# Expert-layer tail: last six row tiles moved from the vector engine to ScalarE and TensorE, with an earlier gated combine on the vector engine

A Trainium2 kernel in raw Bass, reviewed for correctness before it was run.

## The reference

~~~python
import numpy as np
import jax
import jax.numpy as jnp
def _softmax(x, axis=-1):
    return jax.nn.softmax(x, axis=axis)
def _gelu(x):
    return jax.nn.gelu(x, approximate=True)
def _silu(x):
    return jax.nn.silu(x)
def _sigmoid(x):
    return jax.nn.sigmoid(x)
def _layernorm(x, axis=-1, eps=1e-05):
    m = jnp.mean(x, axis=axis, keepdims=True)
    v = jnp.var(x, axis=axis, keepdims=True)
    return (x - m) / jnp.sqrt(v + eps)
def _scatter_add(tgt, idx, src, axis=0):
    return tgt.at[idx].add(src)
def _segment_sum(src, seg, n):
    return jax.ops.segment_sum(src, seg, n)
kernel_name = 'mk_vit_tower_d1_tok_img768_r4_a4e7ed'
def setup_inputs(seed: int=0):
    np.random.seed(seed)
    _w = jnp.asarray
    def _rec_inputs():
        import jax
        import jax.numpy as jnp
        _rk = jax.random.key(seed)
        x = -0.000596345 + 1.00056 * jax.random.normal(jax.random.fold_in(_rk, 1), (16, 3, 64, 64), jnp.float32)
        return x
    x = _rec_inputs()
    def _L0_tok_setup():
        import jax, jax.numpy as jnp
        import numpy as np
        B = 16
        IMG = 64
        CH = 3
        EMBED = 64
        GP = 16
        PRE = [1, 2, 4]
        N_LEVELS = 3
        FUSED = EMBED * N_LEVELS
        def hilbert_flat_indices(n):
            t = np.arange(n * n, dtype=np.int64)
            x = np.zeros(n * n, dtype=np.int64)
            y = np.zeros(n * n, dtype=np.int64)
            s = 1
            while s < n:
                rx = 1 & t // 2
                ry = 1 & (t ^ rx)
                swap = ry == 0
                flip = swap & (rx == 1)
                x = np.where(flip, s - 1 - x, x)
                y = np.where(flip, s - 1 - y, y)
                x2 = np.where(swap, y, x)
                y2 = np.where(swap, x, y)
                x, y = (x2, y2)
                x = x + s * rx
                y = y + s * ry
                t = t // 4
                s *= 2
            return y * n + x
        def _level(x, idx, W, b, p, gp):
            Bsz, C, H, _ = x.shape
            h = H // p
            t = x.reshape(Bsz, C, h, p, h, p).transpose(0, 2, 4, 3, 5, 1).reshape(Bsz, h * h, p * p * C)
            t = t[:, idx]
            t = t.reshape(Bsz, h * h // gp, gp * p * p * C)
            return t @ W.T + b
        def _interp_linear(x, n_out):
            L = x.shape[1]
            pos = (jnp.arange(n_out, dtype=jnp.float32) + 0.5) * (L / n_out) - 0.5
            pos = jnp.clip(pos, 0.0, L - 1)
            i0 = jnp.floor(pos).astype(jnp.int32)
            i1 = jnp.minimum(i0 + 1, L - 1)
            w = (pos - i0).astype(x.dtype)
            return x[:, i0] * (1.0 - w)[None, :, None] + x[:, i1] * w[None, :, None]
        key = jax.random.key(seed)
        ks = jax.random.split(key, 9)
        inp = {'x': jax.random.normal(ks[0], (B, CH, IMG, IMG), jnp.float32)}
        for i, p in enumerate(PRE):
            din = CH * p * p * GP
            inp[f'W{i}'] = jax.random.normal(ks[1 + 2 * i], (EMBED, din), jnp.float32) * din ** (-0.5)
            inp[f'b{i}'] = jax.random.normal(ks[2 + 2 * i], (EMBED,), jnp.float32) * 0.02
        inp['Wf'] = jax.random.normal(ks[7], (FUSED, FUSED), jnp.float32) * FUSED ** (-0.5)
        inp['bf'] = jax.random.normal(ks[8], (FUSED,), jnp.float32) * 0.02
        for i, p in enumerate(PRE):
            inp[f'idx{i}'] = jnp.asarray(hilbert_flat_indices(IMG // p), jnp.int32)
        return inp
    _L0_tok_all = _L0_tok_setup()
    _L0_tok_in = {k: v for k, v in _L0_tok_all.items() if k in ('W0', 'b0', 'W1', 'b1', 'W2', 'b2', 'Wf', 'bf', 'idx0', 'idx1', 'idx2')}
    del _L0_tok_all
    def _L0_attn_setup():
        import jax, jax.numpy as jnp
        import numpy as np
        EMBED = 192
        HEADS = 12
        HEAD_DIM = EMBED // HEADS
        LN_EPS = 1e-05
        key = jax.random.key(seed)
        k1, k2, k3 = jax.random.split(key, 3)
        B, T = (2, 1024)
        x = jax.random.normal(k1, (B, T, EMBED), dtype=jnp.float32)
        w_qkv = jax.random.normal(k2, (EMBED, 3 * EMBED), dtype=jnp.float32) * EMBED ** (-0.5)
        w_out = jax.random.normal(k3, (EMBED, EMBED), dtype=jnp.float32) * EMBED ** (-0.5)
        b_out = jnp.zeros((EMBED,), dtype=jnp.float32)
        ln_g = jnp.ones((EMBED,), dtype=jnp.float32)
        ln_b = jnp.zeros((EMBED,), dtype=jnp.float32)
        return {'x': x, 'w_qkv': w_qkv, 'w_out': w_out, 'b_out': b_out, 'ln_g': ln_g, 'ln_b': ln_b}
    _L0_attn_all = _L0_attn_setup()
    _L0_attn_in = {k: v for k, v in _L0_attn_all.items() if k in ('w_qkv', 'w_out', 'b_out', 'ln_g', 'ln_b')}
    del _L0_attn_all
    def _L0_ffn_setup():
        import jax, jax.numpy as jnp
        import numpy as np
        D_MODEL = 192
        N_EXPERTS = 16
        TOP_K = 2
        D_FF = 4 * D_MODEL
        B, L = (4, 512)
        key = jax.random.key(seed)
        ks = jax.random.split(key, 6)
        s_in = 1.0 / np.sqrt(D_MODEL)
        s_ff = 1.0 / np.sqrt(D_FF)
        x = jax.random.normal(ks[0], (B, L, D_MODEL), dtype=jnp.float32)
        Wr = jax.random.uniform(ks[1], (N_EXPERTS, D_MODEL), jnp.float32, -s_in, s_in)
        W1 = jax.random.uniform(ks[2], (N_EXPERTS, D_MODEL, D_FF), jnp.float32, -s_in, s_in)
        b1 = jax.random.uniform(ks[3], (N_EXPERTS, D_FF), jnp.float32, -s_in, s_in)
        W2 = jax.random.uniform(ks[4], (N_EXPERTS, D_FF, D_MODEL), jnp.float32, -s_ff, s_ff)
        b2 = jax.random.uniform(ks[5], (N_EXPERTS, D_MODEL), jnp.float32, -s_ff, s_ff)
        return {'x': x, 'Wr': Wr, 'W1': W1, 'b1': b1, 'W2': W2, 'b2': b2}
    _L0_ffn_all = _L0_ffn_setup()
    _L0_ffn_in = {k: v for k, v in _L0_ffn_all.items() if k in ('Wr', 'W1', 'b1', 'W2', 'b2')}
    del _L0_ffn_all
    return {'x': x, 'L0_tok_W0': _L0_tok_in['W0'], 'L0_tok_b0': _L0_tok_in['b0'], 'L0_tok_W1': _L0_tok_in['W1'], 'L0_tok_b1': _L0_tok_in['b1'], 'L0_tok_W2': _L0_tok_in['W2'], 'L0_tok_b2': _L0_tok_in['b2'], 'L0_tok_Wf': _L0_tok_in['Wf'], 'L0_tok_bf': _L0_tok_in['bf'], 'L0_tok_idx0': _L0_tok_in['idx0'], 'L0_tok_idx1': _L0_tok_in['idx1'], 'L0_tok_idx2': _L0_tok_in['idx2'], 'L0_attn_w_qkv': _L0_attn_in['w_qkv'], 'L0_attn_w_out': _L0_attn_in['w_out'], 'L0_attn_b_out': _L0_attn_in['b_out'], 'L0_attn_ln_g': _L0_attn_in['ln_g'], 'L0_attn_ln_b': _L0_attn_in['ln_b'], 'L0_ffn_Wr': _L0_ffn_in['Wr'], 'L0_ffn_W1': _L0_ffn_in['W1'], 'L0_ffn_b1': _L0_ffn_in['b1'], 'L0_ffn_W2': _L0_ffn_in['W2'], 'L0_ffn_b2': _L0_ffn_in['b2']}
def reference(x, L0_tok_W0, L0_tok_b0, L0_tok_W1, L0_tok_b1, L0_tok_W2, L0_tok_b2, L0_tok_Wf, L0_tok_bf, L0_tok_idx0, L0_tok_idx1, L0_tok_idx2, L0_attn_w_qkv, L0_attn_w_out, L0_attn_b_out, L0_attn_ln_g, L0_attn_ln_b, L0_ffn_Wr, L0_ffn_W1, L0_ffn_b1, L0_ffn_W2, L0_ffn_b2):
    import jax
    import jax.numpy as jnp
    def _L0_tok_ref(x, W0, b0, W1, b1, W2, b2, Wf, bf, idx0, idx1, idx2):
        import jax, jax.numpy as jnp
        import numpy as np
        B = 16
        IMG = 64
        CH = 3
        EMBED = 64
        GP = 16
        PRE = [1, 2, 4]
        N_LEVELS = 3
        FUSED = EMBED * N_LEVELS
        def hilbert_flat_indices(n):
            t = np.arange(n * n, dtype=np.int64)
            x = np.zeros(n * n, dtype=np.int64)
            y = np.zeros(n * n, dtype=np.int64)
            s = 1
            while s < n:
                rx = 1 & t // 2
                ry = 1 & (t ^ rx)
                swap = ry == 0
                flip = swap & (rx == 1)
                x = np.where(flip, s - 1 - x, x)
                y = np.where(flip, s - 1 - y, y)
                x2 = np.where(swap, y, x)
                y2 = np.where(swap, x, y)
                x, y = (x2, y2)
                x = x + s * rx
                y = y + s * ry
                t = t // 4
                s *= 2
            return y * n + x
        def _level(x, idx, W, b, p, gp):
            Bsz, C, H, _ = x.shape
            h = H // p
            t = x.reshape(Bsz, C, h, p, h, p).transpose(0, 2, 4, 3, 5, 1).reshape(Bsz, h * h, p * p * C)
            t = t[:, idx]
            t = t.reshape(Bsz, h * h // gp, gp * p * p * C)
            return t @ W.T + b
        def _interp_linear(x, n_out):
            L = x.shape[1]
            pos = (jnp.arange(n_out, dtype=jnp.float32) + 0.5) * (L / n_out) - 0.5
            pos = jnp.clip(pos, 0.0, L - 1)
            i0 = jnp.floor(pos).astype(jnp.int32)
            i1 = jnp.minimum(i0 + 1, L - 1)
            w = (pos - i0).astype(x.dtype)
            return x[:, i0] * (1.0 - w)[None, :, None] + x[:, i1] * w[None, :, None]
        Ws = [(idx0, W0, b0, PRE[0]), (idx1, W1, b1, PRE[1]), (idx2, W2, b2, PRE[2])]
        outs = [_level(x, idx, W, b, p, GP) for idx, W, b, p in Ws]
        n_tokens = outs[0].shape[1]
        outs = [outs[0]] + [_interp_linear(o, n_tokens) for o in outs[1:]]
        y = jnp.concatenate(outs, axis=-1)
        return y @ Wf.T + bf
    def _L0_attn_ref(x, w_qkv, w_out, b_out, ln_g, ln_b):
        import jax, jax.numpy as jnp
        import numpy as np
        EMBED = 192
        HEADS = 12
        HEAD_DIM = EMBED // HEADS
        LN_EPS = 1e-05
        B, T, E = x.shape
        qkv = jnp.einsum('bte,ef->btf', x, w_qkv)
        q, k, v = jnp.split(qkv, 3, axis=-1)
        def split_heads(t):
            return t.reshape(B, T, HEADS, HEAD_DIM).transpose(0, 2, 1, 3)
        q, k, v = map(split_heads, (q, k, v))
        scores = jnp.einsum('bhtd,bhsd->bhts', q, k) / jnp.sqrt(jnp.float32(HEAD_DIM))
        attn = jax.nn.softmax(scores, axis=-1)
        out = jnp.einsum('bhts,bhsd->bhtd', attn, v)
        out = out.transpose(0, 2, 1, 3).reshape(B, T, E)
        y = jnp.einsum('bte,ef->btf', out, w_out) + b_out
        mu = jnp.mean(y, axis=-1, keepdims=True)
        var = jnp.var(y, axis=-1, keepdims=True)
        y = (y - mu) * jax.lax.rsqrt(var + LN_EPS) * ln_g + ln_b
        return y
    def _L0_ffn_ref(x, Wr, W1, b1, W2, b2):
        import jax, jax.numpy as jnp
        import numpy as np
        D_MODEL = 192
        N_EXPERTS = 16
        TOP_K = 2
        D_FF = 4 * D_MODEL
        B, L = (4, 512)
        logits = jnp.einsum('bld,ed->ble', x, Wr)
        probs = jax.nn.softmax(logits, axis=-1)
        top_p, top_idx = jax.lax.top_k(probs, TOP_K)
        gating = jnp.sum(jax.nn.one_hot(top_idx, N_EXPERTS, dtype=probs.dtype) * top_p[..., None], axis=-2)
        gate_e = jnp.moveaxis(gating, -1, 0)
        def step(y, params):
            W1e, b1e, W2e, b2e, ge = params
            h = jax.nn.gelu(jnp.einsum('bld,df->blf', x, W1e) + b1e, approximate=False)
            out = jnp.einsum('blf,fd->bld', h, W2e) + b2e
            return (y + ge[..., None] * out, None)
        y0 = jnp.zeros_like(x)
        y, _ = jax.lax.scan(step, y0, (W1, b1, W2, b2, gate_e))
        return x + y
    h = _L0_tok_ref(x, L0_tok_W0, L0_tok_b0, L0_tok_W1, L0_tok_b1, L0_tok_W2, L0_tok_b2, L0_tok_Wf, L0_tok_bf, L0_tok_idx0, L0_tok_idx1, L0_tok_idx2)
    h = h + _L0_attn_ref(_layernorm(h, axis=-1), L0_attn_w_qkv, L0_attn_w_out, L0_attn_b_out, L0_attn_ln_g, L0_attn_ln_b)
    h = h + _L0_ffn_ref(_layernorm(h, axis=-1), L0_ffn_Wr, L0_ffn_W1, L0_ffn_b1, L0_ffn_W2, L0_ffn_b2)
    return h
_drawn_inputs = setup_inputs
def setup_inputs(seed=0):
    import zlib
    import numpy as np
    out = dict(_drawn_inputs(seed))
    spreads = {'L0_attn_b_out': (0.0, 0.1), 'L0_attn_ln_g': (1.0, 0.2), 'L0_attn_ln_b': (0.0, 0.1)}
    factors = {'L0_ffn_Wr': 3.468,
     'L0_ffn_W1': 3.513,
     'L0_ffn_b1': 8.0,
     'L0_ffn_W2': 3.254,
     'L0_ffn_b2': 8.0}
    for name, (base, spread) in spreads.items():
        noise = np.random.default_rng([zlib.crc32(name.encode()), seed]).standard_normal(out[name].shape)
        drawn = base * np.exp(spread * noise) if base else spread * noise
        out[name] = jnp.asarray(drawn.astype(out[name].dtype))
    for name, factor in factors.items():
        out[name] = (out[name] * factor).astype(out[name].dtype)
    return out
~~~

## The kernel before

This version passed the check below.

Parts that the change does not touch are left out, as marked.

~~~python
import concourse.bass as bass
from concourse import mybir
from contextlib import ExitStack
def vit_tower(nc, x0, x1, x2, w0t, w1t, w2t, b012, wft, bf, idx0, idx1, idx2, w_qkv, w_out, b_out, ln_g, ln_b,
              wrt, ew1, eb1, ew2, eb2, c_ident, c_tri, c_interp1, c_interp2, c_iota, out):
    fp32, bf16, i32, u32 = mybir.dt.float32, mybir.dt.bfloat16, mybir.dt.int32, mybir.dt.uint32
    ALU, ACT, AX = mybir.AluOpType, mybir.ActivationFunctionType, mybir.AxisListType
    ds = bass.ds
    P = 128
    B, T, E = out.shape
    TT = T // P
    NT = B * TT
    GP = 16
    C0, C1, C2 = (a.shape[1] // B for a in (x0, x1, x2))
    T1, T2 = idx1.shape[0] // GP, idx2.shape[0] // GP
    EM = w0t.shape[1]
    KH = E // 2
    HD, HEADS = 16, E // 16
    U, HU = 4, HEADS // 4
    HH = HEADS // 2
    G, GU = HEADS // 4, 4
    TURN, READY = (1, 0, 3, 2), (2, 4, 4)
    NPART = 3
    QPART, KPART = (0, 1, 2, 0, 1, 0), (0, 0, 0, 1, 1, 2)
    KS = len(QPART) * HD
    KM = KS + NPART
    X0, X1, X2 = GP * C0, GP * C1, GP * C2
    QC = 2 * E // P
    STAGE = (slice(0, 2), slice(2, QC))
    RUNS = {0: ((0, 0, P), (1, 0, E - P), (1, E - P, P)), 1: ((2, 0, P),)}
    NX1, NX2 = X1 // KH, X2 // P
    G1, B2 = GP // NX1, P // T2
    assert X0 + T2 + T1 == P
    NE, _, FF = ew1.shape
    FC = FF // P
    TOPK = 2
    PAIRS = TOPK * NT
    NTILE = PAIRS + NE - 1
    SEEN = 11
    NEARLY = 15
    assert TOPK * TT * SEEN - (NE - 1) >= NEARLY and NEARLY % 3 == 0
    NREST = NTILE - NEARLY
    NLANE, BY3, SHIFT = NREST // 4, 171, 9
    assert all(n * BY3 >> SHIFT == n // 3 for n in range(P))
    SEG = P + NT * P
    RW, PR = E + 16, 16
    OFF = 2 * NT * P + P + 2 * P * PR
    EPS = 1e-5
    SCALE = 1.0 / HD ** 0.5
    slot_d = nc.dram_tensor("slot_rows", (NE * SEG + P * PR, RW), fp32).ap()
    g1_d = nc.dram_tensor("level1_patches", (idx1.shape[0], x1.shape[1]), fp32).ap()
    g2_d = nc.dram_tensor("level2_patches", (idx2.shape[0], x2.shape[1]), fp32).ap()
    o2_d = nc.dram_tensor("level2_rows", (B * T2, E), fp32).ap()
    qk_d = nc.dram_tensor("qk_parts", (2, 2, NPART, E, T), bf16).ap()
    RT, HC, NK = P // 2, FC // 2, 2 * E // P
    assert NK * RT == E and NK == 3
    NW = 3
    NTOK, FIRST = NT * P, NT * P + P
    bias_d = nc.dram_tensor("expert_biases", (NE, P, FC + E), fp32).ap()
    pair_d = nc.dram_tensor("pair_rows", (2 * OFF, E), fp32).ap()
    ctx = ExitStack()
    with ctx:
        def sb(name, shape, dt=fp32):
            return ctx.enter_context(nc.sbuf_tensor(name, shape, dt))
        def ps(name, shape):
            return ctx.enter_context(nc.psum_tensor(name, shape, fp32))
        def sem(name):
            return ctx.enter_context(nc.semaphore(name))
        ident = sb("ident", [P, P])
        ident16 = sb("ident16", [P, P], bf16)
        tri = sb("tri", [P, P])
# ... lines 72 to 152 left out
        LIVE = 2 * T + TT * (2 * NE + 16 + TOPK) + TT * NE // 2 + TOPK * TT * (2 * NE + 1)
# ... lines 154 to 195 left out
        PAD = NE // 2
# ... lines 197 to 212 left out
        NB = 4
# ... lines 214 to 233 left out
        r_diag = late([P, 3, P])
        rowi = late([P, NTILE], i32)
        offm = late([P, NTILE])
        tab = late([P, NTILE], i32)
        r_new = late([P, NTILE], i32)
        t_dst = late([P, NTILE], i32)
        seen_g = late([P, NE])
        seen_le = late([P, NEARLY, NE])
        seen_st = late([P, NEARLY, NE])
        seen_s = late([P, NEARLY])
        under_q0 = carve(shared, N_QK1 + N_X2 - LIVE)
        w1h = [under_q0([P, NK, FF // 2]) for w in range(NW)]
        w2b = [under_q0([P, FC, E]) for w in range(NW)]
        bias = [under_q0([P, FC + E]) for w in range(NW)]
        CT, NC = 4, NT // 4
        over_q1 = carve(shared, n_shared)
        over_q1([P, N_QK1 + N_X2])
        part = [over_q1([P, CT, E]) for c in range(12)]
        part += [v[p][:, :, :, :].rearrange("p t h d -> p (t h d)").rearrange("p (t e) -> p t e", e=E) for p in range(2)]
        part += [xr[p][:, :, :, :].rearrange("p t k c -> p (t k c)")[:, 0:CT * E].rearrange("p (t e) -> p t e", e=E)
                 for p in range(2)]
        pair = [part[0:NC], part[NC:2 * NC]]
        BK = ps("BK", [P, 8, 512])
        S, ST, M0, M1 = BK[:, 0:HU, :], BK[:, HU:2 * HU, :], BK[:, 6, :], BK[:, 7, :]
        def own_bank(n, which):
            return which == 1 and isinstance(n, int) and n == 0
        H = [[BK[:, b + c // HC, c % HC * P:(c % HC + 1) * P] for c in range(FC)] for b in (0, 6, 4)]
        LO, HI = slice(0, RT), slice(RT, P)
        XT = BK[:, 2:4, 0:P].rearrange("p h (s t) -> p h s t", s=2)
        Y = [BK[:, 4 + h, 0:E] for h in range(2)]
        def hidden(t):
            if t < NEARLY:
                return H[2 if t == 1 else 0]
            return H[(t - NEARLY + 1) % 2]
        names = ("ld_const ld_idx0 ld_idx1 ld_idx2 ga0 ga1 ga2 dve_init pool_init act_xs "
                 "pe_xT pe_h pe_x1T pe_q pe_k pe_v pe_s pe_nmT pe_st pe_pv "
                 "pe_oT pe_onT pe_yat pe_x2T pe_lg act_xT act_x1T act_q act_k act_nmT act_exp "
                 "act_oT act_onT act_x2T dve_max pool_nmp pool_nm dve_on dve_rden act_h dve_st1 dve_mv1 dve_x1 dve_q dve_k pool_q3 pool_k3 act_q2 act_k2 act_v "
                 "act_yb dve_st2 dve_mv2 dve_yn dve_st3 dve_mv3 dve_x2 dve_lg dve_pick dve_ls dve_cnt dve_pr dve_adr act_ex pe_rk act_xc dve_ln pool_vid st_id0 st_id1 pool_rs1 pool_rs2 pool_rs3 "
                 "pe_wT act_wT pe_wf act_wf dve_wf dve_g1 dve_b pe_x2T_ act_x2T_ pe_o2 dve_o2 st_o2 ld_x2 ld_o2 pe_x1T_ act_x1T_ pe_o1 act_o1 st_g2 st_g1 ld_g1 st_qA0 st_qA1 st_qB0 st_qB1 ld_qk0 ld_qk1 ld_mx0 ld_mx1 pool_var1 pool_var2 pool_var3 pool_ln pool_h2 pool_r "
                 "r_dve r_diagd pe_row pe_tot r_tab r_early "
                 "m_x0 m_x1 m_x2 m_x3 m_wa0 m_wa1 m_wa2 m_wb0 m_wb1 m_wb2 m_f0 m_f1 m_f2 m_f3 m_tr m_xT m_s1 m_gelu m_s2 m_y "
                 "m_sc0 m_sc1 m_sc2 m_sc3 ld_p0 ld_p1 ld_p2 ld_p3 ld_p4 ld_p5 ld_p6 ld_p7 c_first c_out c_gated "
                 "out_done dve_lane st_bias m_b0 m_b1 m_b2 r_hot").split()
        s = {n: sem(n) for n in names}
        N_QK = 16 * (NPART + len(KPART))
        n_const = 16 * 20
        block = ctx.enter_context(nc.Block())
        LAST, DEFER = B - 1, 3
        def over_images(eng, step, low, high, first, drain=None):
            def present(i):
                return lambda d: 0 <= i + d < B
            def everywhere(d):
                return True
            for i in range(-high, first):
                step(i, i % 2, present(i))
            with eng.Fori(1, B // 2 - 2) as k:
                step(2 * k + first - 2, first % 2, everywhere)
                step(2 * k + first - 1, 1 - first % 2, everywhere)
            for i in range(first + B - 6, LAST if drain else B - low):
                step(i, i % 2, present(i))
            if drain:
                drain()
        def apart(eng):
            eng.wait_ge(s["ld_const"], n_const)
        def half(i, p):
            return (i - p) // 2
        def wait_prev(eng, which, count):
            if not (isinstance(count, int) and count <= 0):
                eng.wait_ge(which, count)
        def moe_loads(sp):
# ... lines 305 to 307 left out
            def rows(t):
                at = sp.value_load(rowi[0:1, t:t + 1], min_val=0, max_val=NE * SEG + P * PR - P)
                if t == 0:
                    for p in range(2):
                        sp.wait_ge(s[f"st_id{p}"], 16 * TOPK * TT * ((SEEN + 1 - p) // 2) + 16)
                wait_prev(sp, s["m_xT"], t - NB + 1)
                sp.dma_start(xt[t % NB][:, :], slot_d[ds(at, P), :]).then_inc(s[f"m_x{t % NB}"], 16)
            def chosen(t):
                e = sp.value_load(tab[0:1, t:t + 1], min_val=0, max_val=NE - 1)
                new = sp.value_load(r_new[0:1, t:t + 1], min_val=0, max_val=1) if t >= NW else None
                return e, new
            def first(t, e, new):
                w = t % NW
                wait_prev(sp, s["m_s1"], t - NW + 1)
                for h in range(2):
                    sp.dma_start(w1h[w][h * RT:(h + 1) * RT, :, :],
                                 ew1[ds(e, 1), :, h * (FF // 2):(h + 1) * (FF // 2)].rearrange("a (k r) f -> r (a k) f", r=RT),
                                 cond=new) \
                        .then_inc(s[f"m_wa{w}"], 16)
            def biases(t, e, new):
                w = t % NW
                wait_prev(sp, s["m_y"], t - NW + 1)
                sp.dma_start(bias[w][:, :], bias_d[ds(e, 1), :, :].rearrange("a p n -> p (a n)"), cond=new) \
                    .then_inc(s[f"m_b{w}"], 16)
            def second(t, e, new):
                w = t % NW
                wait_prev(sp, s["m_s2"], t - NW + 1)
                sp.dma_start(w2b[w][:, :, :], ew2[ds(e, 1), :, :].rearrange("a (c p) d -> p (a c) d", p=P),
                             cond=new) \
                    .then_inc(s[f"m_wb{w}"], 16)
            one = chosen(0)
            first(0, *one)
            rows(0)
            rows(1)
            two = chosen(1)
            first(1, *two)
            biases(0, *one)
            rows(2)
            three = chosen(2)
            first(2, *three)
            biases(1, *two)
            biases(2, *three)
            rows(3)
            second(0, *one)
            second(1, *two)
            second(2, *three)
            before = None
            for t in range(NW, NTILE):
                if t == NEARLY:
                    biases(t - 1, *before)
                    second(t - 1, *before)
                    sp.wait_ge(s["r_tab"], 1)
                now = chosen(t)
                first(t, *now)
                if NW < t != NEARLY:
                    biases(t - 1, *before)
                    second(t - 1, *before)
                before = now
            biases(NTILE - 1, *before)
            second(NTILE - 1, *before)
            sp.wait_ge(s["r_hot"], 1)
            counts = [sp.value_load(r_tr[2][0:1, m:m + 1], min_val=16 * (PAIRS // NB), max_val=16 * (NTILE // NB + 1))
                      for m in range(NB)]
            for m in range(NB):
                sp.wait_ge(s[f"m_sc{NB - 1 - m}"], counts[m])
            for c in range(NC):
                for k, row in ((0, 0), (1, FIRST)):
                    sp.dma_start(pair[k][c], pair_d[row:row + NTOK, :].rearrange("(p t) e -> p t e", t=NT)
                                 [:, c * CT:(c + 1) * CT, :]).then_inc(s[f"ld_p{c}"], 16)
            for c in range(NC):
                sp.wait_ge(s["c_out"], c + 1)
                sp.dma_start(out.rearrange("b (t p) e -> p (b t) e", p=P)[:, c * CT:(c + 1) * CT, :],
                             hr[:, c * CT:(c + 1) * CT, :]).then_inc(s["out_done"], 16)
            sp.wait_ge(s["out_done"], 16 * NC)
            for b in range(NB):
                sp.wait_ge(s[f"m_sc{b}"], 16 * ((NTILE - b + NB - 1) // NB))
        def early_total(pe):
            nc.tensor.matmul(M0[:, TT * (E + NE):TT * (E + NE) + NE], ones16[:, :], cum[:, SEEN % 2, 0, :], start=True, stop=True) \
                .then_inc(s["pe_tot"], 1)
        def total(pe):
            pe.wait_ge(s["dve_cnt"], B)
            nc.tensor.matmul(M1[:, 0:NE], ones16[:, :], cum[:, B % 2, 0, :], start=True, stop=True).then_inc(s["pe_tot"], 1)
        def table_rows(pe):
            pe.wait_ge(s["r_diagd"], 3)
            nc.tensor.matmul(M1[:, 0:3 * P], ones[:, :], r_diag[:, :, :].rearrange("p k t -> p (k t)"),
                             start=True, stop=True).then_inc(s["pe_row"], 1)
        def t_rows(pe, t):
            r = t % NB
            if t < NEARLY:
                pe.wait_ge(s[f"m_x{r}"], 16 * (t // NB) + 16)
            else:
                pe.wait_ge(s[f"m_f{r}"], 16 * ((t - NEARLY) // NB) + 16)
            wait_prev(pe, s["m_xT"], t)
            for f in range(2):
                for h, k in enumerate((LO, HI)):
                    last = nc.tensor.matmul(XT[:, h, f, :], xt[r][k, f * RT:f * RT + P], ident[k, k],
                                            start=True, stop=True, is_transpose=True)
            last.then_inc(s["m_tr"], 1)
        def t_up(pe, t):
            p, w = t % 2, t % NW
            pe.wait_ge(s["m_xT"], t + 1)
            pe.wait_ge(s[f"m_wa{w}"], 32 * (t // NW) + 32)
            if t == NEARLY:
                pe.wait_ge(s["r_tab"], 1)
            wait_prev(pe, s["m_gelu"], t if 2 < t < NEARLY else t - 1)
            for c in range(HC):
                for k in range(NK):
                    for h, rows in enumerate((LO, HI)):
                        last = nc.tensor.matmul(hidden(t)[h * HC + c], w1h[w][rows, (k + h) % NK, c * P:(c + 1) * P],
                                                xtT[p][rows, k, :], start=(c == 0 and k == 0), stop=(k == NK - 1),
                                                skip_group_check=True)
            last.then_inc(s["m_s1"], 1)
        def t_down(pe, t):
            p, w = t % 2, t % NW
            pe.wait_ge(s["m_gelu"], 2 if t == 0 else t + 1)
            pe.wait_ge(s[f"m_wb{w}"], 16 * (t // NW) + 16)
            wait_prev(pe, s["m_y"], t)
            for c in range(FC):
                for h, rows in enumerate((LO, HI)):
                    last = nc.tensor.matmul(Y[h], hT[p][rows, c * P:(c + 1) * P], w2b[w][rows, c, :],
                                            start=(c == 0), stop=(c == FC - 1))
            last.then_inc(s["m_s2"], 1)
        def moe_tensor(pe):
            for t in range(NEARLY, NTILE):
                t_up(pe, t)
                if t + 1 < NTILE:
                    t_rows(pe, t + 1)
                t_down(pe, t - 1)
            t_down(pe, NTILE - 1)
        def early_rows(act, t):
            at = act.value_load(rowi[0:1, t:t + 1], min_val=0, max_val=NE * SEG + P * PR - P)
            act.wait_ge(s["m_xT"], t - NB + 1)
            nc.scalar.dma_start(xt[t % NB][:, :], slot_d[ds(at, P), :]).then_inc(s[f"m_x{t % NB}"], 16)
        def t_gelu(act, t):
            p = t % 2
            w = t % NW
            act.wait_ge(s[f"m_b{w}"], 16 * (t // NW) + 16)
            act.wait_ge(s["m_s1"], t + 1)
            wait_prev(act, s["m_s2"], t - 1)
            for c in range(FC):
                last = nc.scalar.activation(hT[p][:, c * P:(c + 1) * P], hidden(t)[c], ACT.Gelu, bias=bias[w][:, c:c + 1])
            last.then_inc(s["m_gelu"], 1)
        def moe_scalar(act):
            for t in range(NEARLY, NTILE):
                t_gelu(act, t)
                if t == NEARLY + NREST // 2:
                    act.wait_ge(s["dve_ls"], B)
                    own = ex[:, NT - DEFER * TT:NT, :]
                    nc.scalar.activation(own, own, ACT.Exp).then_inc(s["act_ex"], 1)
                    nc.scalar.activation(warm[:, :], epsc[:, 0:1], ACT.Gelu)
            act.wait_ge(s["r_hot"], 2)
            for c in range(NC):
                act.wait_ge(s[f"ld_p{c}"], 32)
                for t in range(CT):
                    last = nc.scalar.activation(pair[1][c][:, t, :], pair[1][c][:, t, :], ACT.Copy,
                                                scale=r_gate[1][:, c * CT + t:c * CT + t + 1])
                last.then_inc(s["c_gated"], 1)
        done = [0]
        def then(dve, ins):
            done[0] += 1
            ins.then_inc(s["r_dve"], 1)
            dve.wait_ge(s["r_dve"], done[0])
        def running(dve, first, a, b):
            V = nc.vector
            c, sh = first, 1
            for d in (a, b, a, b):
                then(dve, V.tensor_tensor(d[:, PAD:], c[:, PAD:], c[:, PAD - sh:PAD + NE - sh], ALU.add))
                c, sh = d, 2 * sh
            assert sh == NE == 2 * PAD
        def early_counts(dve):
            dve.wait_ge(s["pe_tot"], 1)
            nc.vector.tensor_scalar(seen_i[:, PAD:], M0[:, TT * (E + NE):TT * (E + NE) + NE], float(-P), None, ALU.add) \
                .then_inc(s["r_early"], 1)
        every = run_f[1][:, PAD:].unsqueeze(1).to_broadcast([P, NEARLY, NE])
        def early_ends(dve):
            V = nc.vector
            dve.wait_ge(s["r_early"], 1)
            then(dve, V.tensor_scalar(seen_i[:, PAD:], seen_i[:, PAD:], P.bit_length() - 1, None, ALU.arith_shift_right))
            running(dve, seen_i, *run_f)
        def early_entries(dve):
            V = nc.vector
            V.tensor_scalar(seen_g[:, :], seen_i[:, PAD:], float(-P), float(SEG), ALU.mult, ALU.add)
            then(dve, V.tensor_tensor(seen_le[:, :, :], every, early_place[:, :].unsqueeze(2).to_broadcast([P, NEARLY, NE]),
                                      ALU.is_le))
            V.tensor_tensor(seen_st[:, :, :], seen_le[:, :, :], seen_g[:, :].unsqueeze(1).to_broadcast([P, NEARLY, NE]),
                            ALU.mult)
            then(dve, V.tensor_reduce(r_tfs[:, 0:NEARLY], seen_le[:, :, :], AX.X, ALU.add))
        def early_lists(dve):
            V = nc.vector
            then(dve, V.tensor_reduce(seen_s[:, :], seen_st[:, :, :], AX.X, ALU.add))
            V.tensor_tensor(r_new[:, NW:NEARLY], r_tfs[:, NW:NEARLY], r_tfs[:, 0:NEARLY - NW], ALU.not_equal)
            V.tensor_scalar(tab[:, 0:NEARLY], r_tfs[:, 0:NEARLY], 0.0, None, ALU.add)
            V.tensor_tensor(rowi[:, 0:NEARLY], early_base[:, :], seen_s[:, :], ALU.add).then_inc(s["r_early"], 1)
        def early_taken(dve):
            V = nc.vector
# ... lines 503 to 505 left out
        def table_ends(dve):
            V = nc.vector
# ... lines 508 to 514 left out
        def table_places(dve):
            V = nc.vector
# ... lines 517 to 524 left out
            then(dve, V.scalar_tensor_tensor(r_x4[:, 0:1], place_of[:, :], r_s[:, 0:1], r_d[:, :], ALU.subtract, ALU.add))
            V.tensor_scalar(r_x4[:, 1:2], r_x4[:, 0:1], float(P), float(P), ALU.mult, ALU.add)
            then(dve, V.tensor_reduce(r_t[:, :], r_oh[:, :], AX.X, ALU.add))
            then(dve, V.tensor_tensor(r_t[:, :], r_t[:, :], r_x4[:, 1:2], ALU.min))
            V.tensor_tensor(r_x4[:, 2:3], r_x4[:, 1:2], r_t[:, :], ALU.subtract)
            V.scalar_tensor_tensor(r_x4[:, 3:4], r_e[:, :], float(SEG), r_t[:, :], ALU.mult, ALU.add)
            then(dve, V.tensor_scalar(r_e[:, :], r_e[:, :], float(NE - 1), None, ALU.min))
            V.tensor_scalar(r_diag[:, 0, :], ident[:, :], r_e[:, 0:1], None, ALU.mult).then_inc(s["r_diagd"], 1)
            V.tensor_scalar(r_diag[:, 1, :], ident[:, :], r_x4[:, 3:4], None, ALU.mult).then_inc(s["r_diagd"], 1)
            V.tensor_scalar(r_diag[:, 2, :], ident[:, :], r_x4[:, 2:3], None, ALU.mult).then_inc(s["r_diagd"], 1)
        def table_lists(dve):
            V = nc.vector
            dve.wait_ge(s["pe_row"], 1)
            r_tf, r_at, r_dup = (M1[:, k * P:k * P + NREST] for k in range(3))
            V.tensor_copy(rowi[:, NEARLY:NTILE], r_at)
            V.tensor_copy(r_tfs[:, NEARLY:NTILE], r_tf)
            then(dve, V.tensor_copy(tab[:, NEARLY:NTILE], r_tf))
            V.tensor_tensor(r_new[:, NEARLY:NTILE], r_tfs[:, NEARLY:NTILE], r_tfs[:, NEARLY - NW:NTILE - NW], ALU.not_equal) \
                .then_inc(s["r_tab"], 1)
            V.tensor_scalar(offm[:, NEARLY:NTILE], r_dup, pid[:, 0:1], float(OFF), ALU.is_gt, ALU.mult)
        def t_across(dve, t):
            V = nc.vector
            p = t % 2
            dve.wait_ge(s["m_tr"], t + 1)
            if t < NEARLY:
                V.tensor_copy(t_dst[:, t:t + 1], xt[t % NB][:, E:E + 1])
            else:
                V.tensor_tensor(t_dst[:, t:t + 1], xt[t % NB][:, E:E + 1], offm[:, t:t + 1], ALU.add)
            wait_prev(dve, s["m_s1"], t - 1)
            V.tensor_copy(xtT[p][:, 0:2, :].rearrange("p s (h t) -> p s h t", h=2),
                          XT[:, :, :, :].rearrange("p h s t -> p s h t"))
            V.tensor_copy(xtT[p][LO, 2, :].rearrange("p (h t) -> p h t", h=2), XT[HI, :, 1, :])
            V.tensor_copy(xtT[p][HI, 2, :].rearrange("p (h t) -> p h t", h=2), XT[LO, :, 0, :]) \
                .then_inc(s["m_xT"], 1)
        def t_biased(dve, t):
            V = nc.vector
            w, r = t % NW, t % NB
            dve.wait_ge(s["m_s2"], t + 1)
            wait_prev(dve, s[f"m_sc{r}"], 16 * (t // NB))
            then(dve, V.tensor_tensor(ysum[r][:, :], Y[0], bias[w][:, FC:FC + E], ALU.add))
            V.tensor_tensor(ysum[r][:, :], Y[1], ysum[r][:, :], ALU.add).then_inc(s["m_y"], 1)
        def moe_vector(dve):
            V = nc.vector
            for t in range(NEARLY - 2, NTILE):
                t_biased(dve, t)
                if t + 3 < NTILE:
                    t_across(dve, t + 3)
                if t == NEARLY + 4:
                    then(dve, V.tensor_scalar(r_tr[0][:, :], iota[:, 0:NB], ends[:, NE - 1:NE], float(NEARLY), ALU.add, ALU.add))
                    then(dve, V.tensor_scalar(r_tr[1][:, :], r_tr[0][:, :], 2, None, ALU.arith_shift_right))
                    then(dve, V.tensor_copy(r_trf[:, :], r_tr[1][:, :]))
                    V.tensor_scalar(r_tr[2][:, :], r_trf[:, :], 16.0, None, ALU.mult).then_inc(s["r_hot"], 1)
                if t == NEARLY + NREST // 2 + 2:
                    dve.wait_ge(s["act_ex"], B - DEFER + 1)
                    then(dve, V.tensor_reduce(r_sum[:, :], ex[:, :, 0:NE], AX.X, ALU.add))
                if t == NEARLY + NREST // 2 + 3:
                    then(dve, V.reciprocal(r_gate[0], r_sum[:, :]))
                    V.tensor_tensor(r_gate[1], ex[:, :, NE + 1], r_gate[0], ALU.mult).then_inc(s["r_hot"], 1)
            dve.wait_ge(s["pool_r"], B)
            for c in range(NC):
                dve.wait_ge(s[f"ld_p{c}"], 32)
                for t in range(c * CT, (c + 1) * CT):
                    last = V.scalar_tensor_tensor(hr[:, t, :], pair[0][c][:, t - c * CT, :], r_gate[0][:, t:t + 1],
                                                  hr[:, t, :], ALU.mult, ALU.add)
                last.then_inc(s["c_first"], 1)
                h = hr[:, c * CT:(c + 1) * CT, :]
                dve.wait_ge(s["c_gated"], c + 1)
                dve.wait_ge(s["c_first"], c + 1)
                V.tensor_tensor(h, h, pair[1][c], ALU.add).then_inc(s["c_out"], 1)
        def t_place(pool, t):
            pool.wait_ge(s["m_y"], t + 1)
            nc.gpsimd.indirect_dma_start(pair_d, bass.IndirectOffsetOnAxis(t_dst[:, t:t + 1], 0),
                                         ysum[t % NB][:, :], None).then_inc(s[f"m_sc{t % NB}"], 16)
        def t_fetch(pool, t):
            if t == NEARLY:
                pool.wait_ge(s["r_tab"], 1)
                for p in range(2):
                    pool.wait_ge(s[f"st_id{p}"], 16 * TOPK * TT * B // 2 + 16)
            pool.wait_ge(s["m_xT"], t - NB + 1)
            at = pool.value_load(rowi[0:1, t:t + 1], min_val=0, max_val=NE * SEG + P * PR - P)
            nc.gpsimd.dma_start(xt[t % NB][:, :], slot_d[ds(at, P), :]).then_inc(s[f"m_f{t % NB}"], 16)
        def moe_gpsimd(pool):
            for t in range(NEARLY - 5, NTILE):
                if t + 5 < NTILE:
                    t_fetch(pool, t + 5)
                t_place(pool, t)
        @block.sync
        def _(sp):
            sp.dma_start(i0[:, :, :], idx0.rearrange("(c p g) -> p c g", c=TT, g=GP)).then_inc(s["ld_idx0"], 16)
            sp.dma_start(i2[:, :], idx2.rearrange("(p c) -> p c", p=P)).then_inc(s["ld_idx2"], 16)
            sp.dma_start(i1[:, :], idx1.rearrange("(p c) -> p c", p=P)).then_inc(s["ld_idx1"], 16)
            consts = [
                (ident[:, :], c_ident), (tri[:, :], c_tri), (iota[:, :], c_iota),
                (w0s[:, :], w0t),
                (w1s[:, :, :], w1t.rearrange("(c p) e -> p c e", p=KH)),
# ... lines 620 to 697 left out
        def _(pe):
# ... lines 699 to 868 left out
            def b_rank(j, p):
# ... lines 870 to 872 left out
                nc.tensor.matmul(M0[:, f], ones16[:, :], cum[:, p, :, :].rearrange("p t e -> p (t e)"),
                                 start=False, stop=True).then_inc(s["pe_rk"], 1)
            def step(i, p, on):
                q = 1 - p
# ... lines 877 to 1069 left out
        def _(act):
            act.wait_ge(s["ld_const"], n_const)
            def copies():
                act.wait_ge(s["pe_wT"], 1)
                nc.scalar.activation(wT[:, :], BK[0:EM, 0:2, :].rearrange("p b n -> p (b n)")[:, 0:X2 + X1 + X0],
                                     ACT.Copy).then_inc(s["act_wT"], 1)
                act.wait_ge(s["pe_wf"], 1)
                nc.scalar.activation(w2f[:, :, :].rearrange("p (b c) e -> p b c e", c=2),
# ... lines 1078 to 1083 left out
                nc.scalar.activation(x2Ts[:, :, :, :].rearrange("p k c t -> p (k c t)"),
                                     BK[:, 0:3, :].rearrange("p b n -> p (b n)"), ACT.Copy).then_inc(s["act_x2T_"], 1)
                act.wait_ge(s["act_wf"], 2)
                nc.scalar.dma_start(bias_d[:, :, 0:FC].rearrange("e p c -> p e c"), b1T[:, :, :]).then_inc(s["st_bias"], 16)
                nc.scalar.dma_start(bias_d[:, :, FC:FC + E], eb2.unsqueeze(1).to_broadcast([NE, P, E])) \
                    .then_inc(s["st_bias"], 16)
                act.wait_ge(s["pe_x1T_"], 1)
                nc.scalar.activation(x1Ts[:, :, :, :].rearrange("p b c t -> p (b c t)"),
                                     BK[0:KH, 3:7, :].rearrange("p b n -> p (b n)"), ACT.Copy).then_inc(s["act_x1T_"], 1)
                for b in range(B // 2):
                    act.wait_ge(s["pe_o1"], b + 1)
# ... lines 1095 to 1097 left out
            def f_xT(n):
                act.wait_ge(s["pe_xT"], n + 1)
                wait_prev(act, s["pe_h"], n)
                nc.scalar.activation(hl[0:X0, :], M0[0:X0, 0:T], ACT.Copy).then_inc(s["act_xT"], 1)
            def f_x1T(n, p):
                act.wait_ge(s["pe_x1T"], n + 1)
# ... lines 1104 to 1113 left out
            def f_qk2(n, which, ready, done):
                act.wait_ge(ready, n + 1)
                c = STAGE[which]
                nc.scalar.activation(qk[:, 1, c, :], qkr[:, c, :], ACT.Copy).then_inc(done, 1)
            def f_v(n, p):
                act.wait_ge(s["pe_v"], n + 1)
# ... lines 1120 to 1123 left out
            def a_nmT(i, v):
                act.wait_ge(s["pe_nmT"], 2 * i + v + 1)
                wait_prev(act, s[f"ld_mx{v}"], 16 * i)
                nc.scalar.activation(nmT[:, v, :], M1[0:NPART * HH, 0:T], ACT.Copy).then_inc(s["act_nmT"], 1)
            def a_exp(i, u, src=ST):
                if isinstance(i, int) and U * i + TURN.index(u) == 0:
# ... lines 1130 to 1133 left out
            def a_oT(i, u, src=M1):
                act.wait_ge(s["pe_pv"], G * i + u + 1)
                if u == 0:
                    wait_prev(act, s["pe_oT"], TT * i)
                nc.scalar.activation(oT[:, u, :], src[:, 0:T], ACT.Copy).then_inc(s["act_oT"], 1)
            def b_onT(j, src=M1):
                act.wait_ge(s["pe_onT"], j + 1)
                wait_prev(act, s["pe_yat"], j)
                nc.scalar.activation(onT[0:KH, :], src[0:KH, :], ACT.Copy).then_inc(s["act_onT"], 1)
            def b_x2T(j, src=M1):
                act.wait_ge(s["pe_x2T"], j + 1)
                wait_prev(act, s["pe_lg"], j)
                nc.scalar.activation(x2T[:, :], src[0:KH, :], ACT.Copy).then_inc(s["act_x2T"], 1)
            def f_xs(n):
                wait_prev(act, s["pe_xT"], n)
# ... lines 1149 to 1160 left out
            def b_ex(j):
                act.wait_ge(s["dve_ls"], j + 1)
                nc.scalar.activation(ex[:, ds(TT * j, TT), :], ls[:, :, :], ACT.Exp).then_inc(s["act_ex"], 1)
            def b_xc(j, p):
                act.wait_ge(s[f"st_id{p}"], 16 * TOPK * TT * half(j, p) + 16)
# ... lines 1166 to 1255 left out
        def _(dve):
# ... lines 1257 to 1273 left out
            nc.vector.tensor_scalar(wqkv[:, :, 0:E], wqkv[:, :, 0:E], SCALE, None, ALU.mult)
            nc.vector.tensor_copy(ident16[:, :], ident[:, :]).then_inc(s["dve_init"], 1)
            nc.vector.memset(taken[:, NE:NE + 1], 0.0)
            dve.wait_ge(s["pool_init"], 6)
# ... lines 1278 to 1288 left out
            def lanes():
# ... lines 1290 to 1295 left out
                V = nc.vector
# ... lines 1297 to 1345 left out
            def f_qk(n, which, ready, done):
# ... lines 1347 to 1350 left out
                nc.vector.scalar_tensor_tensor(qkr[:, c, :], src[:, 0:part.shape[1] * T].rearrange("p (c t) -> p c t", t=T),
                                               1.0, part, ALU.mult, ALU.subtract).then_inc(done, 1)
            def a_max(i, u):
                dve.wait_ge(s["pe_s"], U * i + u + 1)
                if u == 0:
                    wait_prev(dve, s["pool_nm"], 2 * i)
                nc.vector.tensor_reduce(negmax[:, :, HU * u:HU * u + HU].rearrange("p t h -> p h t"),
                                        S[:, :, :].rearrange("p a (t k) -> p a t k", t=TT), AX.X, ALU.max,
                                        negate=True).then_inc(s["dve_max"], 1)
            def b_on(j, t, src=M1):
                dve.wait_ge(s["pe_oT"], TT * j + t + 1)
# ... lines 1362 to 1424 left out
            def b_adr(j, p):
# ... lines 1426 to 1434 left out
                nc.vector.scalar_tensor_tensor(adr[p][:, :, :], ix[:, :, 0:TOPK].rearrange("p t k -> p k t"), float(SEG),
                                               rks[:, :, :], ALU.mult, ALU.add).then_inc(s["dve_adr"], 1)
            def step(i, p, on):
                q = 1 - p
# ... lines 1439 to 1484 left out
            def ln_own(j):
# ... lines 1486 to 1488 left out
                nc.vector.tensor_tensor(yg[:, :, :], yn[:, :, :], lng_b[:, :].unsqueeze(1).to_broadcast([P, TT, E]),
                                        ALU.mult).then_inc(s["dve_ln"], 1)
                dve.wait_ge(s["dve_ln"], 1)
                nc.vector.tensor_tensor(yl[:, :, :], yg[:, :, :], lnb_b[:, :].unsqueeze(1).to_broadcast([P, TT, E]),
# ... lines 1493 to 1572 left out
        def _(pool):
# ... lines 1574 to 1617 left out
            def a_nm(i, v):
# ... lines 1619 to 1621 left out
                one = ones[:, 0:TT * HH].rearrange("p (t h) -> p t h", t=TT)
                nc.gpsimd.tensor_tensor(nm[:, v, :, 0, :], m, one, ALU.mult).then_inc(s["pool_nmp"], 1)
                pool.wait_ge(s["pool_nmp"], at + 1)
                nc.gpsimd.tensor_tensor(rest, m, nm[:, v, :, 0, :], ALU.subtract).then_inc(s["pool_nmp"], 1)
                pool.wait_ge(s["pool_nmp"], at + 2)
                nc.gpsimd.tensor_tensor(nm[:, v, :, 1, :], rest, one, ALU.mult).then_inc(s["pool_nmp"], 1)
                pool.wait_ge(s["pool_nmp"], at + 3)
                nc.gpsimd.tensor_tensor(nm[:, v, :, 2, :], rest, nm[:, v, :, 1, :], ALU.subtract) \
                    .then_inc(s["pool_nm"], 1)
            def ln(j):
                hj = hr[:, ds(TT * j, TT), :]
                pool.wait_ge(s["dve_yn"], j + 1)
                nc.gpsimd.tensor_tensor(yg[:, :, :], yn[:, :, :], lng_b[:, :].unsqueeze(1).to_broadcast([P, TT, E]),
                                        ALU.mult).then_inc(s["pool_ln"], 1)
                pool.wait_ge(s["pool_ln"], 2 * j + 1)
                nc.gpsimd.tensor_tensor(yl[:, :, :], yg[:, :, :], lnb_b[:, :].unsqueeze(1).to_broadcast([P, TT, E]),
# ... lines 1638 to 1752 left out
def kernel(**inputs):
# ... lines 1754 to 1759 left out
    B, C, H, _ = x.shape
    T, P = 256, 128
# ... lines 1762 to 1768 left out
    arrays = {
# ... lines 1770 to 1780 left out
        "c_iota": np.tile(np.arange(P, dtype=np.float32), (P, 1)),
# ... lines 1782 to 1784 left out
    args = [nc.dram_tensor(n, v.shape, mybir.dt.from_np(v.dtype), kind="ExternalInput").ap()
            for n, v in arrays.items()]
    args.append(nc.dram_tensor("out", (B, T, 192), mybir.dt.float32, kind="ExternalOutput").ap())
# ... lines 1788 to 1791 left out
~~~

## The change

The last six of the 79 expert tiles are usually padding, so the final combine should not queue behind them. From tile `LATE` on, TensorE adds the output bias with an identity matmul and accumulates all of the down projection in `Y[0]`. ScalarE copies `Y[0]` out, moves the late transposed rows across, and issues the last four weight loads. This frees SyncE to start the pair loads, and the vector engine to apply both gates itself with `scalar_tensor_tensor`, as soon as the real tiles have landed.

~~~diff
--- before.py
+++ after.py
@@ -39,8 +39,10 @@
     SEEN = 11
     NEARLY = 15
     assert TOPK * TT * SEEN - (NE - 1) >= NEARLY and NEARLY % 3 == 0
     NREST = NTILE - NEARLY
+    LATE = NTILE - 3 * NE // 8
+    AHEAD = 2
     NLANE, BY3, SHIFT = NREST // 4, 171, 9
     assert all(n * BY3 >> SHIFT == n // 3 for n in range(P))
     SEG = P + NT * P
     RW, PR = E + 16, 16
@@ -272,9 +274,9 @@
                  "act_yb dve_st2 dve_mv2 dve_yn dve_st3 dve_mv3 dve_x2 dve_lg dve_pick dve_ls dve_cnt dve_pr dve_adr act_ex pe_rk act_xc dve_ln pool_vid st_id0 st_id1 pool_rs1 pool_rs2 pool_rs3 "
                  "pe_wT act_wT pe_wf act_wf dve_wf dve_g1 dve_b pe_x2T_ act_x2T_ pe_o2 dve_o2 st_o2 ld_x2 ld_o2 pe_x1T_ act_x1T_ pe_o1 act_o1 st_g2 st_g1 ld_g1 st_qA0 st_qA1 st_qB0 st_qB1 ld_qk0 ld_qk1 ld_mx0 ld_mx1 pool_var1 pool_var2 pool_var3 pool_ln pool_h2 pool_r "
                  "r_dve r_diagd pe_row pe_tot r_tab r_early "
                  "m_x0 m_x1 m_x2 m_x3 m_wa0 m_wa1 m_wa2 m_wb0 m_wb1 m_wb2 m_f0 m_f1 m_f2 m_f3 m_tr m_xT m_s1 m_gelu m_s2 m_y "
-                 "m_sc0 m_sc1 m_sc2 m_sc3 ld_p0 ld_p1 ld_p2 ld_p3 ld_p4 ld_p5 ld_p6 ld_p7 c_first c_out c_gated "
+                 "m_sc0 m_sc1 m_sc2 m_sc3 ld_p0 ld_p1 ld_p2 ld_p3 ld_p4 ld_p5 ld_p6 ld_p7 c_first c_out "
                  "out_done dve_lane st_bias m_b0 m_b1 m_b2 r_hot").split()
         s = {n: sem(n) for n in names}
         N_QK = 16 * (NPART + len(KPART))
         n_const = 16 * 20
@@ -351,9 +353,9 @@
             second(0, *one)
             second(1, *two)
             second(2, *three)
             before = None
-            for t in range(NW, NTILE):
+            for t in range(NW, LATE + AHEAD):
                 if t == NEARLY:
                     biases(t - 1, *before)
                     second(t - 1, *before)
                     sp.wait_ge(s["r_tab"], 1)
@@ -362,10 +364,10 @@
                 if NW < t != NEARLY:
                     biases(t - 1, *before)
                     second(t - 1, *before)
                 before = now
-            biases(NTILE - 1, *before)
-            second(NTILE - 1, *before)
+            biases(LATE + AHEAD - 1, *before)
+            second(LATE + AHEAD - 1, *before)
             sp.wait_ge(s["r_hot"], 1)
             counts = [sp.value_load(r_tr[2][0:1, m:m + 1], min_val=16 * (PAIRS // NB), max_val=16 * (NTILE // NB + 1))
                       for m in range(NB)]
             for m in range(NB):
@@ -421,8 +423,15 @@
             p, w = t % 2, t % NW
             pe.wait_ge(s["m_gelu"], 2 if t == 0 else t + 1)
             pe.wait_ge(s[f"m_wb{w}"], 16 * (t // NW) + 16)
             wait_prev(pe, s["m_y"], t)
+            if t >= LATE:
+                nc.tensor.matmul(Y[0], ident[:, :], bias[w][:, FC:FC + E], start=True, stop=False)
+                for c in range(FC):
+                    last = nc.tensor.matmul(Y[0], hT[p][:, c * P:(c + 1) * P], w2b[w][:, c, :],
+                                            start=False, stop=(c == FC - 1))
+                last.then_inc(s["m_s2"], 1)
+                return
             for c in range(FC):
                 for h, rows in enumerate((LO, HI)):
                     last = nc.tensor.matmul(Y[h], hT[p][rows, c * P:(c + 1) * P], w2b[w][rows, c, :],
                                             start=(c == 0), stop=(c == FC - 1))
@@ -446,23 +455,55 @@
             wait_prev(act, s["m_s2"], t - 1)
             for c in range(FC):
                 last = nc.scalar.activation(hT[p][:, c * P:(c + 1) * P], hidden(t)[c], ACT.Gelu, bias=bias[w][:, c:c + 1])
             last.then_inc(s["m_gelu"], 1)
+        def late_across(act, t):
+            p = t % 2
+            act.wait_ge(s["m_tr"], t + 1)
+            nc.scalar.activation(t_dst[:, t:t + 1], xt[t % NB][:, E:E + 1], ACT.Identity, bias=offm[:, t:t + 1])
+            act.wait_ge(s["m_s1"], t - 1)
+            nc.scalar.activation(xtT[p][:, 0:2, :].rearrange("p s (h t) -> p s h t", h=2),
+                                 XT[:, :, :, :].rearrange("p h s t -> p s h t"), ACT.Copy)
+            nc.scalar.activation(xtT[p][LO, 2, :].rearrange("p (h t) -> p h t", h=2), XT[HI, :, 1, :], ACT.Copy)
+            nc.scalar.activation(xtT[p][HI, 2, :].rearrange("p (h t) -> p h t", h=2), XT[LO, :, 0, :], ACT.Copy) \
+                .then_inc(s["m_xT"], 1)
+        def late_copied(act, t):
+            r = t % NB
+            act.wait_ge(s["m_s2"], t + 1)
+            act.wait_ge(s[f"m_sc{r}"], 16 * (t // NB))
+            nc.scalar.activation(ysum[r][:, :], Y[0], ACT.Copy).then_inc(s["m_y"], 1)
+        def late_weights(act, t):
+            w = t % NW
+            e = act.value_load(tab[0:1, t:t + 1], min_val=0, max_val=NE - 1)
+            new = act.value_load(r_new[0:1, t:t + 1], min_val=0, max_val=1)
+            act.wait_ge(s["m_s1"], t - NW + 1)
+            for h in range(2):
+                nc.scalar.dma_start(w1h[w][h * RT:(h + 1) * RT, :, :],
+                                    ew1[ds(e, 1), :, h * (FF // 2):(h + 1) * (FF // 2)].rearrange("a (k r) f -> r (a k) f", r=RT),
+                                    cond=new) \
+                    .then_inc(s[f"m_wa{w}"], 16)
+            act.wait_ge(s["m_y"], t - NW + 1)
+            nc.scalar.dma_start(bias[w][:, :], bias_d[ds(e, 1), :, :].rearrange("a p n -> p (a n)"), cond=new) \
+                .then_inc(s[f"m_b{w}"], 16)
+            act.wait_ge(s["m_s2"], t - NW + 1)
+            nc.scalar.dma_start(w2b[w][:, :, :], ew2[ds(e, 1), :, :].rearrange("a (c p) d -> p (a c) d", p=P),
+                                cond=new) \
+                .then_inc(s[f"m_wb{w}"], 16)
         def moe_scalar(act):
             for t in range(NEARLY, NTILE):
+                if t + 1 >= LATE + AHEAD and t + 1 < NTILE:
+                    late_across(act, t + 1)
                 t_gelu(act, t)
+                if t > LATE:
+                    late_copied(act, t - 1)
+                if LATE <= t < NTILE - AHEAD:
+                    late_weights(act, t + AHEAD)
                 if t == NEARLY + NREST // 2:
                     act.wait_ge(s["dve_ls"], B)
                     own = ex[:, NT - DEFER * TT:NT, :]
                     nc.scalar.activation(own, own, ACT.Exp).then_inc(s["act_ex"], 1)
                     nc.scalar.activation(warm[:, :], epsc[:, 0:1], ACT.Gelu)
-            act.wait_ge(s["r_hot"], 2)
-            for c in range(NC):
-                act.wait_ge(s[f"ld_p{c}"], 32)
-                for t in range(CT):
-                    last = nc.scalar.activation(pair[1][c][:, t, :], pair[1][c][:, t, :], ACT.Copy,
-                                                scale=r_gate[1][:, c * CT + t:c * CT + t + 1])
-                last.then_inc(s["c_gated"], 1)
+            late_copied(act, NTILE - 1)
         done = [0]
         def then(dve, ins):
             done[0] += 1
             ins.then_inc(s["r_dve"], 1)
@@ -564,11 +605,11 @@
             then(dve, V.tensor_tensor(ysum[r][:, :], Y[0], bias[w][:, FC:FC + E], ALU.add))
             V.tensor_tensor(ysum[r][:, :], Y[1], ysum[r][:, :], ALU.add).then_inc(s["m_y"], 1)
         def moe_vector(dve):
             V = nc.vector
-            for t in range(NEARLY - 2, NTILE):
+            for t in range(NEARLY - 2, LATE):
                 t_biased(dve, t)
-                if t + 3 < NTILE:
+                if t + 3 < LATE + AHEAD:
                     t_across(dve, t + 3)
                 if t == NEARLY + 4:
                     then(dve, V.tensor_scalar(r_tr[0][:, :], iota[:, 0:NB], ends[:, NE - 1:NE], float(NEARLY), ALU.add, ALU.add))
                     then(dve, V.tensor_scalar(r_tr[1][:, :], r_tr[0][:, :], 2, None, ALU.arith_shift_right))
@@ -580,18 +621,21 @@
                 if t == NEARLY + NREST // 2 + 3:
                     then(dve, V.reciprocal(r_gate[0], r_sum[:, :]))
                     V.tensor_tensor(r_gate[1], ex[:, :, NE + 1], r_gate[0], ALU.mult).then_inc(s["r_hot"], 1)
             dve.wait_ge(s["pool_r"], B)
+            dve.wait_ge(s["r_hot"], 2)
             for c in range(NC):
                 dve.wait_ge(s[f"ld_p{c}"], 32)
-                for t in range(c * CT, (c + 1) * CT):
+                at = range(c * CT, (c + 1) * CT)
+                for t in at:
                     last = V.scalar_tensor_tensor(hr[:, t, :], pair[0][c][:, t - c * CT, :], r_gate[0][:, t:t + 1],
                                                   hr[:, t, :], ALU.mult, ALU.add)
                 last.then_inc(s["c_first"], 1)
-                h = hr[:, c * CT:(c + 1) * CT, :]
-                dve.wait_ge(s["c_gated"], c + 1)
                 dve.wait_ge(s["c_first"], c + 1)
-                V.tensor_tensor(h, h, pair[1][c], ALU.add).then_inc(s["c_out"], 1)
+                for t in at:
+                    last = V.scalar_tensor_tensor(hr[:, t, :], pair[1][c][:, t - c * CT, :], r_gate[1][:, t:t + 1],
+                                                  hr[:, t, :], ALU.mult, ALU.add)
+                last.then_inc(s["c_out"], 1)
         def t_place(pool, t):
             pool.wait_ge(s["m_y"], t + 1)
             nc.gpsimd.indirect_dma_start(pair_d, bass.IndirectOffsetOnAxis(t_dst[:, t:t + 1], 0),
                                          ysum[t % NB][:, :], None).then_inc(s[f"m_sc{t % NB}"], 16)
~~~

## The check

The check is the build for the chip, then a run in the instruction-level simulator with its race detector on. The run must end, and the outputs must be finite and agree with the reference within bounds. The ways it can end:

A. it passes
B. a data race: two accesses to the same memory (SBUF, PSUM or DRAM) that nothing orders, a PSUM bank conflict among them
C. a semaphore race: a wait that different increments can meet, or an increment or clear that is not ordered with a wait and can change what the wait sees
D. deadlock or hang: instructions wait on each other for ever, whether the build finds the cycle, the simulator stops, or the run times out
E. NaN or inf turns up in an output or on the way
F. wrong values: finite, but they differ from the reference by more than the check allows
G. a read of memory that was never written or still holds another tile's data, or an access out of bounds
H. the build refuses the kernel: no space, an operand or instruction that the hardware rules do not allow, or a check of the builder such as low-precision accumulation
I. the chip stops the program with an error

## The review, before the run

The constants are NTILE = 79, NEARLY = 15, NREST = 64, LATE = 73, AHEAD = 2, NW = 3 and NB = 4.

**Coverage of tiles.**
- Row moves: DVE does `t_across` through 74 (`t + 3 < LATE + AHEAD`). ACT does 75 to 78.
- Results: DVE does `t_biased` through 72. ACT does `late_copied` for 73 to 77 in the loop and 78 after it.
- Weights: SP loads 0 to 74. ACT trips 73 to 76 load 75 to 78.
- No tile is missed or done twice.

**Semaphores that now have two incrementers.**
- `m_xT`: DVE's last increment makes 75. ACT's first follows `m_tr` >= 76, and `t_rows(75)` itself waited for `m_xT` >= 75.
- `m_y`: DVE's last makes 73. `late_copied(73)` waits `m_s2` >= 74, and `t_down(73)` waited `m_y` >= 73.
- `m_wa0`: SP gives 25 × 32 = 800 and ACT's tile 75 makes 832. That load waits `m_s1` >= 73, so PE has already passed its wait for tile 72.
- `m_b` and `m_wb` are handed over the same way through `m_y` and `m_s2`.
- Every handover of increments from one engine to the other is therefore ordered.

**Deadlock, trip by trip on ACT.**
- Trip 73: `late_weights(75)` needs `m_y` >= 73. That comes from DVE after `t_down(72)`, which of ACT's work needs only gelu 72.
- Trip 74: `late_across(75)` needs `t_rows(75)`, which follows `t_up(74)`. That needs `m_gelu` >= 73, already given.
- Trip 74 then runs `late_copied(73)`, giving `m_y` = 74, before `late_weights(76)` asks for 74.
- Trips 75 to 78 repeat this. `t_down(78)` needs `m_y` >= 78 from `late_copied(77)`.
- Pool's last fetch needs `m_xT` >= 75, which DVE alone supplies.
- `late_copied(76)` asks `m_sc0` >= 304, which is 19 placements through tile 72.

**Buffers.**
- `bias[w]`: PE's new read has no direct `m_b` wait. Gelu of the same tile waited for it, and `t_down` waits `m_gelu` >= t+1. The reload waits `m_y`, after both readers.
- `xtT`: `m_s1` >= t-1 covers `t_up(t-2)`. `hT` keeps its `m_s2` wait.
- `ysum`: the `m_sc` wait precedes reuse.
- `offm` is written after the instruction that raises `r_tab`, and ACT now reads it. ACT waits `m_tr`, behind a later DVE `m_xT`, so it is ordered.
- `tab` and `r_new`: PE waited `r_tab` at tile 15 and ACT waited on PE.
- `pair` loads can now overlap tiles 73 to 78. They could already overlap 76 to 78, which used every weight slot, both `xtT` and `hT` buffers and the same small tables. Real tiles are still covered by the runtime `counts`.

**PSUM.** `Y[0]` is bank 4, XT banks 2 and 3, and H for these tiles banks 0/1 or 6/7. The next `t_down` waits `m_y`. The identity matmul has `start=True` over all 128 partitions and E columns, and the last chunk has `stop=True`.

**Numerics.** The output bias is broadcast over partitions, so identity times `bias` is exactly that row. Full-K accumulation equals the sum of the old halves. Destination ids are integers below 2^24, so ACT's Identity with an int32 output is exact.

**Combine.** `r_hot` reaches 2 at DVE trip 50, before the new wait. `c_first` separates the two in-place passes, and `c_out` sits on the last instruction of the second. Indices `t - c * CT` and `r_gate[1][:, t:t+1]` agree.

**Operands.** The XT copy on ACT has three free dimensions and its half copies shift by 64 partitions, in the shapes DVE used. Dynamic DMAs from ACT already occur in `early_rows`. `cond=` on ACT is new, but this is the same HWDGE path as on SP.

**Least trusted place.** `late_across` and `late_weights`: ACT takes over PSUM moves, int32 output and conditional loads whose ordering is mostly transitive. The chains close.

A 86%, B 4%, C 2%, D 2%, E 1%, F 2%, G 1%, H 2%, I 0%.

Forecast: A.

## The result

The version passed the check. It also gave the right result on a Trainium2 chip.

## Which parts matter

Each of these was run through the same check:

- the change without its part at lines 366 to 425 (from `biases(NTILE - 1, *before)`) of the kernel before: deadlocked ("DeadlockException: Deadlock detected! / simulate(): machine quiescent with 17 timeline(s) still parked — deadlock: /   core 0 I-10951: parked on SemWait { wait: SyncWait { sync_type: semaphore, id: 253, ant_name: Some("m_b2"), wait_mode: sem_ge_imm, wait_value: Some(400), wait_reg: None }, receive_overhead_ns: 4 }")

## Why

**Why it holds**

NTILE = 79, LATE = 73, AHEAD = 2, NW = 3, NB = 4. Each of the three jobs for a tile changes hands once.

**Weight loads.** SP's loop `for t in range(NW, LATE + AHEAD)` ends at tile 74. Inside the loop, biases and down weights lag one tile behind, so tile 74's own pair comes from `biases(LATE + AHEAD - 1, *before)` and its `second`. ACT's `if LATE <= t < NTILE - AHEAD` then loads 75 to 78.

The run with lines 366 to 425 left out decides how much that tail matters.
- In SP's code, the call after the loop is then `biases(NTILE - 1, *before)`, that is tile 78. It uses slot 0 and waits for `m_y` >= 76.
- In ACT's code, trip 74 runs `late_across(75)`, then `t_gelu(74)`, and only then `late_copied(73)`.
- `t_gelu(74)` waits for `m_b2` at 16 × 24 + 16 = 400, the wait in the printed message.
- SP has loaded slot 2 for tiles 2, 5, ..., 71, which is 24 loads and 384. The next increment in code order is ACT's own load for tile 77 in trip 75, behind the parked wait.
- `m_y` stands at 73 from DVE's tile 72, and its next increment is `late_copied(73)`, also behind that wait. So ACT waits for a load that SP no longer issues, and SP waits for copies that ACT has not reached.

That line range also takes out the new branch of `t_down`. The old body raises `m_s2` once per tile too, so the tail alone explains the stall, and this run does not test the branch.

**Order inside an ACT trip.** In trip 74 `late_copied(73)` raises `m_y` to 74, and the following `late_weights(76)` waits for `m_y` >= 74. With the two swapped, ACT would wait for its own later instruction. Not run.

**Row moves.** DVE's bound `t + 3 < LATE + AHEAD` ends at tile 74, and ACT begins at 75. `late_across(75)` waits for `m_tr` >= 76, and `t_rows(75)` waited for `m_xT` >= 75. The two engines' increments of `m_xT` are therefore ordered. An overlap of one tile would shift every later `m_xT` count, and a gap would leave `t_up` of the skipped tile waiting for `m_xT`. Not run.

**Output copy.** `late_copied` reads only `Y[0]`, and only because `t_down` from tile 73 on puts the bias and all partitions of every chunk there. Keeping the old body would leave the upper partitions' share in `Y[1]` and drop the bias. Its effect alone was not run. The identity matmul carries `start=True` on the bank of `Y[0]`, and `wait_prev(pe, s["m_y"], t)` keeps it behind the previous read.

**PE's read of `bias[w]`.** It has no `m_b` wait. `t_gelu` has one, and PE waits for `m_gelu` >= t + 1. The reload waits for `m_y`, which comes after PE's read.

**Combine.** `r_gate[1]` is now a per-partition scalar on the engine that wrote it. `dve.wait_ge(s["r_hot"], 2)` orders that. `c_first` separates the two passes over `hr`.

**Not settled.** Real tiles can number from 64 to 79 by the constants. How many the checked inputs need is not shown. If 73 suffice, tiles 73 to 78 only fill spare rows of `pair_d`, and a correct output says little about their arithmetic. The buffer carving is partly left out, so the race detector's silence carries the disjointness of the pair loads from live buffers.

## On a chip

The chip gave the right result too, but on inputs that are not stated. The Trainium skill's page "PSUM — Partial Sum Buffer" says that engines meeting in one bank and quadrant at once raise an error and corrupt data, so the new ScalarE reads of XT and `Y[0]` rest on the semaphore waits and not on observed timing.

## The review in hindsight

The forecast was right. The deciding step was walking ACT trip by trip: `late_copied(73)` gives `m_y` = 74 "before `late_weights(76)` asks for 74". That, with the handover counts, closes the circular waits.

Two gaps in the argument remain. "SP loads 0 to 74" is right, but the review does not show the two calls after the loop on which it rests, and the run with a part left out shows that the `biases` call there is load-bearing. Counting `m_b2` to 400 would have shown this by reading.

The second gap is the overlap argument: "`pair` loads can now overlap tiles 73 to 78". SP's last weight loads, for tile 74, ask only for `m_y` and `m_s2` >= 72, so tile 72 can overlap as well when the runtime `counts` do not include it. The comparison with tiles 76 to 78 also does not cover `xt[3]` and `ysum[3]`, because those three tiles use slots 0 to 2 of the four. The pass shows no race there for these inputs, but the stated argument did not establish it.

## What to carry to other kernels

When a loop of loads is shortened and another engine takes over the rest, recount the calls after the loop: if the loop lags by one item, the epilogue must name the last item of the shortened range. The run with the old epilogue parked on exactly the missing increment. If one engine both raises and waits on a semaphore, check that each raise that a wait needs comes before that wait in its code.
